# A change to a kernel

A Trainium2 kernel in raw Bass. Each change is traced through the code before it is run; then its result is given, and at the end why.

## The inputs

From the reference program:

~~~python
kernel_name = 'mk_seq_preln_d2_jaxref_r4_a6b921'
~~~

The reference program's inputs, by name, type and shape:

~~~text
L0_attn_X: float32 [2, 2048, 256]
L0_attn_Wq: float32 [256, 256]
L0_attn_Wv: float32 [256, 256]
L0_attn_q_norm_w: float32 [16, 16]
L0_attn_v_norm_w: float32 [16, 16]
L0_ffn_Wg: float32 [16, 256]
L0_ffn_bg: float32 [16]
L0_ffn_Wgu: float32 [16, 256, 512]
L0_ffn_bgu: float32 [16, 512]
L0_ffn_Wd: float32 [16, 256, 256]
L0_ffn_bd: float32 [16, 256]
L1_attn_w_down_q: float32 [128, 256]
L1_attn_w_down_kv: float32 [128, 256]
L1_attn_w_up_q: float32 [1024, 128]
L1_attn_w_up_k: float32 [1024, 128]
L1_attn_w_up_v: float32 [1024, 128]
L1_attn_w_out: float32 [256, 1024]
L1_attn_ln_scale: float32 [256]
L1_attn_ln_bias: float32 [256]
L1_ffn_gate_w: float32 [64, 256]
L1_ffn_w_gate: float32 [64, 192, 256]
L1_ffn_w_up: float32 [64, 192, 256]
L1_ffn_w_down: float32 [64, 256, 192]
~~~

## The kernel

This version passes the check below. Parts that the changes do not touch are left out, as marked.

~~~python
import numpy as np
import concourse.bass as bass
from concourse import mybir
from contextlib import ExitStack
F32 = mybir.dt.float32
F32R = mybir.dt.float32r
BF16 = mybir.dt.bfloat16
U32 = mybir.dt.uint32
ACT = mybir.ActivationFunctionType
ALU = mybir.AluOpType
X = mybir.AxisListType.X
B, L, D = 2, 2048, 256
# ... lines 13 to 18 left out
H, DH = 16, 64
PAIRS = B * H // 2
QB = 512
NQB = L // QB
# ... lines 23 to 68 left out
class Chain:
    def __init__(self, eng, sem):
        self.eng, self.sem, self.base, self.n = eng, sem, 0, 0
    def __call__(self, ins):
        self.n += 1
        ins.then_inc(self.sem, 1)
        self.eng.wait_ge(self.sem, self.base + self.n)
    def begin(self, base):
        self.base, self.n = base, 0
# ... lines 78 to 91 left out
class Kernel:
# ... lines 93 to 156 left out
    def linear_attention(self):
# ... lines 158 to 163 left out
        with ctx:
# ... lines 165 to 350 left out
            def _(dve):
# ... lines 352 to 355 left out
                dve.tensor_copy(self.tri[:], self.const("before")).then_inc(s["fixed"], 1)
# ... lines 357 to 404 left out
                def choose(q):
# ... lines 406 to 411 left out
                    for k in range(K):
                        dve.tensor_tensor(entry[:, q % 2, :, k, 1], top[:, :, k], top[:, :, 1 - k], ALU.subtract)
# ... lines 414 to 436 left out
                def split_biases():
# ... lines 438 to 440 left out
                    part(dve.tensor_tensor(brest, bsrc, bpart[:, 0], ALU.subtract))
                    part(dve.tensor_copy(bpart[:, 1], brest))
                    part(dve.tensor_tensor(bsrc, brest, bpart[:, 1], ALU.subtract))
# ... lines 444 to 494 left out
                link(dve.tensor_tensor(off[:], endt[:], ntl[:], ALU.subtract))
# ... lines 496 to 505 left out
                link(dve.tensor_tensor(tbeg, tiles, tbeg, ALU.subtract))
# ... lines 507 to 950 left out
    def project(self):
# ... lines 952 to 960 left out
        with ctx:
# ... lines 962 to 1044 left out
            def _(dve):
# ... lines 1046 to 1072 left out
                def down(c, w):
                    dve.wait_ge(s["ch_ready"], 2 * c + w + 1)
                    dve.tensor_tensor(cl[:, c % 2, w], down_at[w][:], ch[:, c % 2, w].bitcast(F32), ALU.subtract)\
# ... lines 1076 to 1087 left out
                for w in range(3):
                    dve.tensor_tensor(wl[:, w], self.wup[:, w], wh[:, w].bitcast(F32), ALU.subtract).then_inc(s["wl_ready"], 1)
# ... lines 1090 to 1103 left out
            def _(pool):
                for n in range(NC * 2 * G):
# ... lines 1106 to 1108 left out
                    pool.tensor_tensor(rot[:, n % RR, 0], t1[:, n % 2, 0], t2[:, n % 2, 1], ALU.subtract)\
# ... lines 1110 to 1227 left out
    def softmax_attention(self):
        nc = self.nc
        SLOTS = NQB * KC // 2
        PER = SLOTS // NQB
        PAHEAD = PER + 5
        HEADS = B * H
# ... lines 1234 to 1236 left out
        SUMS = PER - 1
        NX = 2 * PER - SUMS
        TAIL = 3
        ctx, sb, ps, sem = self.scope("at")
        with ctx:
# ... lines 1242 to 1246 left out
            cut = sb("cut", [P, 2, QB], U32)
# ... lines 1248 to 1256 left out
            mx = sb("mx", [P, 2, 2 * PER])
            mg = sb("mg", [P, NQB])
            mh = sb("mh", [P, NQB, NQB], F32R)
            ml = sb("ml", [P, NQB, NQB], F32R)
# ... lines 1261 to 1272 left out
            names = ("turns raw0 raw1 kq0 kq1 v0 v1 fixed cut_ready low_ready low0 low1 u_full u_max mg_ready nm_ready "
# ... lines 1274 to 1281 left out
            def sums_before(n):
                return n // PER * SUMS + sum(own_product(c) is None for c in range(2 * (n % PER)))
# ... lines 1284 to 1287 left out
            def maxima_at(base, j):
                if base == 0 and j < PAHEAD and j % 3 > 0:
# ... lines 1290 to 1292 left out
            def _(sp):
# ... lines 1294 to 1310 left out
                def rows(pr, hh, qb):
                    sp.wait_ge(s["nm_ready"], pr * (2 * NQB) + (hh * NQB + qb + 1))
                    stand_alone(sp, s["turns"])
                    at = slice(qb * QB, (qb + 1) * QB)
                    for r, src in ((MROW, mh), (MROW + 1, ml)):
                        sp.dma_start(q2[hh][r:r + 1, at].bitcast(F32), src[:, qb].bitcast(F32)).then_inc(s[f"row{qb}"], 16)
                def low_rows(block_):
                    sp.wait_ge(s["o_ready"], block_ + 3)
                    if block_ > 1:
                        sp.wait_ge(s["o_added"], block_ - 1)
                    sp.dma_start(o_lo[1:DH, block_ % 2], o_all[DH + 1:P, block_ % 2]).then_inc(s[f"o{block_ % 2}_low"], 16)
# ... lines 1322 to 1328 left out
                def head(pr, hh, first, last):
# ... lines 1330 to 1335 left out
                    for qb in range(NQB):
                        block_ = (2 * pr + hh) * NQB + qb
                        if block_ > 0:
                            low_rows(block_ - 1)
# ... lines 1340 to 1343 left out
                        if block_ > 0:
                            store_o((block_ - 1) // (2 * NQB), (block_ - 1) // NQB % 2, (block_ - 1) % NQB)
# ... lines 1346 to 1364 left out
                        head(pr, hh, False, False)
                        ahead(pr, hh)
                        if pr * 2 + hh == H:
                            for ob in range(2):
                                sp.wait_ge(s[f"o{ob}_out"], 32 + 64 * H)
                            sp.dma_start(dn[:], self.heads_flat(self.den, 0)).then_inc(s["den"], 16)
                        if pr * 2 + hh == H + 2:
                            sp.wait_ge(s["recip"], 3)
                            for part, src in ((0, rh), (1, rl)):
                                sp.dma_start(self.heads_flat(self.rden[part], 0), src[:].bitcast(F32)).then_inc(s["rden"], 16)
                head(PAIRS - 1, 0, False, False)
                head(PAIRS - 1, 1, False, True)
                low_rows(HEADS * NQB - 1)
                store_o(PAIRS - 1, 1, NQB - 1)
                for ob in range(2):
                    sp.wait_ge(s[f"o{ob}_out"], 32 + 32 * HEADS * NQB // 2)
                sp.wait_ge(s["rden"], 32)
            @block.gpsimd
            def _(pool):
                link = Chain(pool, s["fixed"])
                link(pool.memset(va[:, :, :, DH:DH + 1].bitcast(F32), 1.0))
                link(pool.memset(vx[:].bitcast(F32), 0.0))
                link(pool.memset(first[:].bitcast(F32), 0.0))
                link(pool.memset(first[:, 0:1].bitcast(F32), 1.0))
                link(pool.memset(o_lo[:], 0.0))
                for i in range(2):
                    link(pool.memset(k2[i][MROW:MROW + 2, :].bitcast(F32), -1.0))
                VQ = KC // NQB
                def split_values(g, hh, half, i):
                    if i == 0:
                        pool.wait_ge(s[f"v{hh}"], half * 16 + 16)
                        if g > 0:
                            pool.wait_ge(s["pv_done"], g * SLOTS + (NP - SLOTS))
                    at = slice(i * VQ, (i + 1) * VQ)
                    pool.tensor_copy(va[:, hh, at, 0:DH], vf[:, hh, at]).then_inc(s["vh_ready"], 1)
                def low_values(g, hh, i):
                    pool.wait_ge(s["vh_ready"], g * NQB + (i + 1))
                    at = slice(i * VQ, (i + 1) * VQ)
                    pool.tensor_tensor(va[:, hh, at, DH + 1:], vf[:, hh, at, 1:], va[:, hh, at, 1:DH].bitcast(F32), ALU.subtract)\
                        .then_inc(s["v_split"], 1)
                def first_column(g, hh):
                    if g > 1:
                        pool.wait_ge(s["sums"], TAIL + (g - 1) * NQB * SUMS)
                    pool.wait_ge(s["vh_ready"], g * NQB + NQB)
                    pool.tensor_tensor(vl0[:, hh].unsqueeze(2), vf[:, hh, :, 0:1], va[:, hh, :, 0:1].bitcast(F32), ALU.subtract)\
                        .then_inc(s["vl0_ready"], 1)
                def own_products(g, hh):
                    pool.wait_ge(s["vl0_ready"], g + 1)
                    pool.tensor_copy(vx[:, hh, 0:NX - 1, 0:1], vl0[:, hh, 1::2].unsqueeze(2)).then_inc(s["vx_ready"], 1)
                    pool.tensor_copy(vx[:, hh, NX - 1:, 0:1], vl0[:, hh, KC - 2:KC - 1].unsqueeze(2)).then_inc(s["vx_ready"], 1)
                def take_low(base, hh, i):
                    pool.wait_ge(s["cut_ready"], base * NQB + (i + 1))
                    pool.wait_ge(s[f"low{i % 2}"], base * 64 + 32 * (i // 2))
                    pool.tensor_tensor(low[:, i % 2], raw[hh][:, i * QB:(i + 1) * QB].bitcast(F32),
                                       cut[:, i % 2].bitcast(F32), ALU.subtract).then_inc(s["low_ready"], 1)
                def first_sums(g, hh, n):
                    qb, c2 = n // PER, n % PER
                    if n == 0:
                        pool.wait_ge(s["vl0_ready"], g + 1)
                    pool.wait_ge(s["p_ready"], g * SLOTS + (n + 1))
                    for j in range(2):
                        c = 2 * c2 + j
                        if own_product(c) is not None:
                            continue
                        p = ph[:, n % NP, j * QB:(j + 1) * QB].bitcast(F32)
                        low0 = vl0[:, hh, c:c + 1].broadcast_to([P, QB])
                        done = g * NQB * SUMS + sums_before(n) + j
                        scaled = (g * NQB + qb) * (SUMS - 1) + c // 2
                        if done > 0:
                            pool.wait_ge(s["sums"], TAIL + done)
                        if c == 0:
                            pool.tensor_tensor(acc[:], p, low0, ALU.mult).then_inc(s["sums"], 1)
                            continue
                        add = part[:, scaled % 2]
                        pool.tensor_tensor(add, p, low0, ALU.mult).then_inc(s["scaled"], 1)
                        pool.wait_ge(s["scaled"], scaled)
                        if c < KC - 4:
                            to = acc[:]
                        else:
                            if g * NQB + qb > 1:
# ... lines 1445 to 1450 stand in the diff
                def head(pr, hh, prepare):
# ... lines 1452 to 1457 stand in the diff
                            continue
                        i = n - 8
                        if 0 <= i < 2 * NQB and i % 2 == 0:
                            take_low(nxt, 1 - hh, i // 2)
                        i = n - SLOTS // 2
                        if 0 <= i < 2 * NQB:
                            if i % 2 == 0:
                                split_values(nxt, 1 - hh, pr + hh, i // 2)
                            else:
                                low_values(nxt, 1 - hh, i // 2)
                        if i == 2 * NQB:
# ... lines 1469 to 1474 stand in the diff
                first_column(0, 0)
                own_products(0, 0)
                for pr in range(PAIRS - 1):
                    head(pr, 0, True)
                    head(pr, 1, True)
                head(PAIRS - 1, 0, True)
                head(PAIRS - 1, 1, False)
                whole(HEADS - 1, NQB - 1)
            @block.vector
            def _(dve):
                def cut_low(base, hh, half, i):
                    if i == 0:
                        loaded(dve, "raw", hh, half, 32)
                    if base > 0:
                        dve.wait_ge(s["low_ready"], base * NQB + (i - 1))
                    dve.tensor_scalar(cut[:, i % 2], raw[hh][:, i * QB:(i + 1) * QB].bitcast(U32), KEEP, None,
                                      ALU.bitwise_and).then_inc(s["cut_ready"], 1)
                def take_low(base, hh, i):
                    dve.wait_ge(s["cut_ready"], base * NQB + (i + 1))
                    if i > 1:
                        dve.wait_ge(s[f"low{i % 2}"], 32 * (i // 2))
                    dve.tensor_tensor(low[:, i % 2], raw[hh][:, i * QB:(i + 1) * QB].bitcast(F32),
                                      cut[:, i % 2].bitcast(F32), ALU.subtract).then_inc(s["low_ready"], 1)
                def maxima(base, hh, j):
                    qb, i = j // PER, j % PER
                    dve.wait_ge(s["u_full"], base * SLOTS + (j + 1))
                    dve.tensor_reduce(mx[:, qb % 2, 2 * i:2 * i + 2], maxima_at(base, j)[:, 0:2], X, ALU.max).then_inc(s["u_max"], 1)
                def stabilisers(base, hh, j):
                    qb = j // PER
                    dve.wait_ge(s["u_max"], base * SLOTS + (j + 1))
                    every = mx[:, qb % 2].rearrange("p (t k) -> p t k", k=4)
                    if base * NQB + qb > 0:
                        dve.wait_ge(s["nm_ready"], base * NQB + qb)
                    dve.tensor_reduce(mg[:], every, X, ALU.max).then_inc(s["mg_ready"], 1)
# ... lines 1509 to 1516 stand in the diff
                    if n >= NP or not isinstance(g, int) or g > 0:
                        dve.wait_ge(s["pv_done"], g * SLOTS + (n + 1))
                    dve.tensor_tensor(pl[:, n % NP], ps_s[:, n % 2], ph[:, n % NP].bitcast(F32), ALU.subtract)\
                        .then_inc(s["pl_ready"], 1)
                def head(pr, hh, prepare):
                    g = pr * 2 + hh
                    nxt = pr * 2 + (hh + 1)
                    for n in range(SLOTS):
                        if n + 1 < SLOTS or prepare:
                            low_part(g, n + 1)
                        i = n - 7
                        cutting = prepare and 0 <= i < 2 * NQB and i % 2 == 0
                        if cutting:
                            cut_low(nxt, 1 - hh, pr + hh, i // 2)
                        j = n + PAHEAD
                        if j < SLOTS:
                            maxima(g, hh, j)
                        elif prepare:
                            maxima(nxt, 1 - hh, j - SLOTS)
                        if g == H + 1 and n in (20, 22, 24):
                            reciprocals((n - 20) // 2)
                        if j % PER == PER - 1:
                            if j < SLOTS:
                                stabilisers(g, hh, j)
                            elif prepare:
                                stabilisers(nxt, 1 - hh, j - SLOTS)
                def reciprocals(step):
                    if step == 0:
                        dve.wait_ge(s["den"], 16)
                        dve.reciprocal(rd[:], dn[:]).then_inc(s["recip"], 1)
                        return
                    dve.wait_ge(s["recip"], step)
                    if step == 1:
                        dve.tensor_copy(rh[:], rd[:]).then_inc(s["recip"], 1)
                    else:
                        dve.tensor_tensor(rl[:], rd[:], rh[:].bitcast(F32), ALU.subtract).then_inc(s["recip"], 1)
                dve.wait_ge(s["fixed"], 7)
                for i in range(NQB):
                    cut_low(0, 0, 0, i)
                    take_low(0, 0, i)
                for j in range(PAHEAD):
                    maxima(0, 0, j)
                    if j % PER == PER - 1:
                        stabilisers(0, 0, j)
                low_part(0, 0)
                for pr in range(PAIRS - 1):
                    head(pr, 0, True)
                    head(pr, 1, True)
                head(PAIRS - 1, 0, True)
                head(PAIRS - 1, 1, False)
            @block.scalar
            def _(act):
                act.sem_inc(s["pv_done"], NP)
                act.sem_inc(s["sums"], TAIL)
                act.sem_inc(s["o_ready"], 2)
                act.sem_inc(s["o0_out"], 32)
                act.sem_inc(s["o1_out"], 32)
                def output(g, qb):
                    act.wait_ge(s["fold_done"], g * NQB + qb + 1)
                    act.wait_ge(s[f"o{qb % 2}_out"], g * 64 + (32 * (qb // 2) + 32))
                    act.activation(o_all[:, qb % 2], ps_v[:, qb % 2], ACT.Copy).then_inc(s["o_ready"], 1)
                def pair(pr):
                    for n in range(2 * SLOTS):
                        act.wait_ge(s["s_full"], pr * (2 * SLOTS) + (n + 1))
                        act.wait_ge(s["pv_done"], pr * (2 * SLOTS) + (n + 1))
                        act.wait_ge(s["sums"], TAIL + pr * (2 * NQB * SUMS) + sums_before(n - NP + 1))
                        act.activation(ph[:, n % NP], ps_s[:, n % 2], ACT.Exp, scale=DH ** -0.5)\
                            .then_inc(s["p_ready"], 1)
                        act.wait_ge(s["p_ready"], pr * (2 * SLOTS) + (n + 1))
                        act.activation(ps_s[:, n % 2], ps_s[:, n % 2], ACT.Exp, scale=DH ** -0.5)\
                            .then_inc(s["pf_ready"], 1)
                        if n % PER == 2 and n > PER:
                            output(pr * 2 + (n - PER) // SLOTS, (n - PER) % SLOTS // PER)
                        elif n == 2 and pr > 0:
                            output(pr * 2 - 1, NQB - 1)
                for pr in range(PAIRS):
                    pair(pr)
                output(HEADS - 1, NQB - 1)
            @block.tensor
            def _(pe):
                pe.wait_ge(s["fixed"], 7)
                def products(base, hh, half, j):
                    qb, i = j // PER, j % PER
                    if j == 0:
                        loaded(pe, "kq", hh, half, 64)
                        for b in range(2):
                            pe.wait_ge(s[f"low{b}"], base * 64 + 64)
                    if base == 0 and j < PAHEAD:
                        if j > 2:
                            pe.wait_ge(s["u_max"], j - 2)
                    else:
                        pe.wait_ge(s["u_max"], base * SLOTS + j)
                    tile = q1[hh][:, qb * QB:(qb + 1) * QB].rearrange("d (p t) -> d t p", t=NQB)[:, i // 2]
                    for w in range(2):
                        kb = i % 2 * 2 + w
                        m = pe.matmul(maxima_at(base, j)[:, w], tile, k1[hh][:, kb * QB:(kb + 1) * QB],
                                      start=True, stop=True)
                    m.then_inc(s["u_full"], 1)
                def scores(g, hh, half, n, j):
                    if n >= SLOTS:
                        g, half, hh, n = g + 1, half + hh, 1 - hh, n - SLOTS
                    qb, c2 = n // PER, n % PER
# ... lines 1619 to 1630 left out
                def values(g, hh, n, j):
                    qb, c2 = n // PER, n % PER
# ... lines 1633 to 1647 left out
                def fold(block_):
                    pe.wait_ge(s["sums"], TAIL + (block_ + 1) * SUMS)
                    pe.matmul(ps_v[:, block_ % 2], first[:], accr[:, block_ % 2], start=False, stop=True).then_inc(s["fold_done"], 1)
                def head(pr, hh, prepare):
                    g, nxt = pr * 2 + hh, pr * 2 + (hh + 1)
                    for n in range(SLOTS):
# ... lines 1654 to 1657 left out
                        if n % PER == 0 and g * NQB + n // PER > 0:
                            fold(g * NQB + n // PER - 1)
# ... lines 1660 to 1676 left out
                fold(HEADS * NQB - 1)
    def output_projection(self):
# ... lines 1679 to 1689 left out
        with ctx:
# ... lines 1691 to 1796 left out
            def _(dve):
# ... lines 1798 to 1825 left out
                def chosen(c):
# ... lines 1827 to 1831 left out
                    dve.tensor_tensor(below[:], ps_l[:, :, 0:E1], top[:, :, 0:1].broadcast_to([P, TC, E1]), ALU.subtract)\
# ... lines 1833 to 1864 left out
                dve.tensor_tensor(rl[:], rd[:], rh[:].bitcast(F32), ALU.subtract).then_inc(s["low_ready"], 1)
# ... lines 1866 to 2207 left out
~~~

## The check

Each version is built for the chip and then run in the instruction-level simulator with its race detector on. The run must end, and the outputs must be finite and agree with the reference within bounds. A version can fail by a data race, a semaphore race, a deadlock, NaN or inf, wrong values, a read of memory that it has not written, or a refusal by the build. The simulator fills memory that was never written with NaN and refuses most reads of bytes that still belong to an earlier tile.

## Change 1, to the kernel above

~~~diff
--- before.py
+++ after.py
@@ -1445,6 +1445,10 @@
                                 pool.wait_ge(s["fold_done"], g * NQB + qb - 1)
                             to = accr[:, qb % 2]
                         pool.tensor_tensor(to, acc[:], add, ALU.add).then_inc(s["sums"], 1)
+                def low_stabilisers(block_):
+                    pool.wait_ge(s["mg_ready"], 2 * (block_ + 1))
+                    pool.tensor_tensor(ml[:, block_ % NQB], mg[:], mh[:, block_ % NQB].bitcast(F32), ALU.subtract)\
+                        .then_inc(s["nm_ready"], 1)
                 def whole(g, qb):
                     pool.wait_ge(s[f"o{qb % 2}_low"], 16 * ((g * NQB + qb) // 2 + 1))
                     pool.tensor_tensor(o_st[:, qb % 2], o_lo[:, qb % 2], o_all[0:DH, qb % 2], ALU.add).then_inc(s["o_added"], 1)
@@ -1452,6 +1456,8 @@
                     g, nxt = pr * 2 + hh, pr * 2 + (hh + 1)
                     for n in range(SLOTS):
                         first_sums(g, hh, n)
+                        if n % PER == 2 and g * NQB + n // PER + 2 < HEADS * NQB:
+                            low_stabilisers(g * NQB + n // PER + 2)
                         if n % PER == 5 and g * NQB + n // PER > 0:
                             whole((g * NQB + n // PER - 1) // NQB, (n // PER - 1) % NQB)
                         if not prepare:
@@ -1469,6 +1475,7 @@
                             first_column(nxt, 1 - hh)
                         if i == 2 * NQB + 1:
                             own_products(nxt, 1 - hh)
+                low_stabilisers(0)
                 for i in range(NQB):
                     split_values(0, 0, 0, i)
                     low_values(0, 0, i)
@@ -1509,8 +1516,6 @@
                     if base > 0:
                         dve.wait_ge(s[f"row{qb}"], base * 32)
                     dve.tensor_reduce(mh[:, qb], every, X, ALU.max).then_inc(s["mg_ready"], 1)
-                    dve.wait_ge(s["mg_ready"], 2 * (base * NQB + (qb + 1)))
-                    dve.tensor_tensor(ml[:, qb], mg[:], mh[:, qb].bitcast(F32), ALU.subtract).then_inc(s["nm_ready"], 1)
                 def low_part(g, n):
                     dve.wait_ge(s["p_ready"], g * SLOTS + (n + 1))
                     dve.wait_ge(s["pf_ready"], g * SLOTS + (n + 1))
~~~

### Trace

1. The diff in order.
- Hunk 1 adds Pool `low_stabilisers(block_)`. It waits on `mg_ready`, reads `mg` and `mh[:, block_ % NQB]`, writes `ml[:, block_ % NQB]` and increments `nm_ready`.
- Hunk 2 calls it in Pool `head` when `n % PER == 2`, with block `g * NQB + n // PER + 2`, bounded by `HEADS * NQB`.
- Hunk 3 calls `low_stabilisers(0)` before Pool's first `split_values`.
- Hunk 4 removes from DVE `stabilisers` the wait `mg_ready >= 2 * (base * NQB + (qb + 1))` and the subtract into `ml` that incremented `nm_ready`.

2. Constants. `L // QB` gives NQB = 4. `mx` has 2 * PER columns, and `rearrange("p (t k) -> p t k", k=4)` reduces them into `mg` of NQB columns, so 2 * PER / 4 = 4 and PER = 8. Then SLOTS = 32, PAHEAD = 13, HEADS = 32, and there are 128 blocks.

3. Hunk 1, operands. `mg`, `mh` and `ml` come from `sb(...)`, so they are in SBUF, which GpSimd may use; nothing is in PSUM. Shapes are [P, NQB] on all three. Subtract of fp32 views into an F32R output is the same form as the removed line, and Pool's printed `va` subtract shows such a form on this engine. No legality fault is visible here.

4. Does Pool read `mg` and `mh` only after both are written? DVE increments `mg_ready` once after each reduce, so block b ends at 2(b+1), and Pool waits for exactly that. Could `mg` be overwritten under Pool's read? DVE keeps `dve.wait_ge(s["nm_ready"], base * NQB + qb)` before the next `mg` reduce, and this now waits for Pool's increment. That closes it, provided every block gets one Pool call.

5. Could `ml[:, qb]` be overwritten while the row DMA of the previous head still reads it? DVE waits `row{qb} >= base * 32` before the `mh` reduce, and Pool waits for that reduce through `mg_ready`. The order is carried across. The SP reader waits `nm_ready`, which follows both `mh` and `ml`. For `mx`, the removed self-wait is covered before the half is reused, since the intervening stabiliser waits for the preceding block's `nm_ready`.

6. Hunk 3: can `low_stabilisers(0)` block the start? Pool has issued its seven `fixed` links first (va, vx, two for `first`, o_lo, two for k2), which is what DVE and PE wait for. DVE does `cut_low` and its own `take_low` for i = 0..3, then `maxima` for j = 0..12, with `stabilisers(0, 0, 7)` raising `mg_ready` to 2. The first products need low, not `va`. Pool passes and `nm_ready` becomes 1. No cycle at this call.

7. Which blocks does DVE produce? In `head`, j = n + 13, and `j % PER == PER - 1` holds for n = 2, 10, 18, 26. That gives j = 15, 23, 31, 39, which are blocks g*4 + 1, + 2, + 3 and + 4. So DVE at n = 2 of head 0 handles block 1.

8. Which blocks does Pool handle? The prologue takes block 0. Head 0 at n = 2 takes 0 + 0 + 2 = 2, n = 10 takes 3, n = 18 takes 4, n = 26 takes 5. Head 1 begins at 4 + 2 = 6. In the last head, g = 31, n = 2 gives 126, n = 10 gives 127, and n = 18 gives 128, which the bound stops. Is block 1 called anywhere? The prologue has only `low_stabilisers(0)` and the loop starts at 2, so block 1 has no call.

9. Running the counters. After block 0, `mg_ready` = 2 and `nm_ready` = 1. DVE at n = 2 passes `nm_ready >= 1` for block 1 and, once its reduces finish, `mg_ready` = 4. Pool at n = 2 runs `pool.wait_ge(s["mg_ready"], 2 * (block_ + 1))` with block_ = 2, so it needs 6. `mg_ready` reaches 6 only after `stabilisers` for block 2 at DVE n = 10, and that begins with `nm_ready >= 2`. The only printed increment of `nm_ready` is now Pool's, and its second comes after that blocked wait. Pool needs 6 from DVE, and DVE needs 2 from Pool.

10. Could another increment break the cycle? ACT's printed priming covers `pv_done`, `sums`, `o_ready`, `o0_out` and `o1_out`, not `nm_ready`. An unseen priming would already have upset the passing count, where SP's `rows` waits `nm_ready` for block index + 1. SP's rows for block 1 also need `nm_ready >= 2`, so the scores of block 1 lack their rows, and DVE may stop even before n = 10.

11. Weighing. Steps 4 to 6 show sound ordering for blocks that are called. The skipped block 1 creates a wait cycle on every schedule in head 0, before any wrong `ml` row can be consumed. The forecast is a hang: Pool held at `mg_ready >= 6`, with DVE and SP short of `nm_ready` 2.

Verdict before the run: it deadlocks (chance of passing: 2 in 100).

### Result

The version deadlocked.

~~~text
DeadlockException: Deadlock detected!
simulate(): machine quiescent with 43 timeline(s) still parked — deadlock:
  core 0 I-17514: parked on SemWait { wait: SyncWait { sync_type: semaphore, id: 115, ant_name: Some("at_nm_ready"), wait_mode: sem_ge_imm, wait_value: Some(2), wait_reg: None }, receive_overhead_ns: 0 }
  core 0 I-19800: parked on SemWait { wait: SyncWait { sync_type: semaphore, id: 114, ant_name: Some("at_mg_ready"), wait_mode: sem_ge_imm, wait_value: Some(6), wait_reg: None }, receive_overhead_ns: 35 }
  core 0 I-25882: parked on SemWait { wait: SyncWait { sync_type: semaphore, id: 121, ant_name: Some("at_p_ready"), wait_mode: sem_ge_imm, wait_value: Some(8), wait_reg: None }, receive_overhead_ns: 11 }
  core 0 I-32923: parked on SemWait { wait: SyncWait { sync_type: semaphore, id: 128, ant_name: Some("at_sums"), wait_mode: sem_ge_imm, wait_value: Some(7), wait_reg: None }, receive_overhead_ns: 8 }
  core 0 I-39546: parked on SemWait { wait: SyncWait { sync_type: semaphore, id: 117, ant_name: Some("at_row1"), wait_mode: sem_ge_imm, wait_value: Some(32), wait_reg: None }, receive_overhead_ns: 29 }
[cut]
~~~

## Trying a fix

Step 8 found it: block 1 has no call. I-19800 is Pool's `at_mg_ready` wait for 6, block 2; I-17514 wants `at_nm_ready` 2, block 1's increment. Both `+ 2` offsets must become `+ 1`; a prologue call for block 1 would leave Pool waiting too early.

~~~diff
--- before.py
+++ after.py
@@ -1457,6 +1457,6 @@
                     for n in range(SLOTS):
                         first_sums(g, hh, n)
-                        if n % PER == 2 and g * NQB + n // PER + 2 < HEADS * NQB:
-                            low_stabilisers(g * NQB + n // PER + 2)
+                        if n % PER == 2 and g * NQB + n // PER + 1 < HEADS * NQB:
+                            low_stabilisers(g * NQB + n // PER + 1)
                         if n % PER == 5 and g * NQB + n // PER > 0:
                             whole((g * NQB + n // PER - 1) // NQB, (n // PER - 1) % NQB)
~~~

Pool then takes blocks 1 to 127 in the same slots n = 2, 10, 18, 26 in which DVE makes them, and the bound stops 128, which DVE does not make. Pool's sums for n are issued before its wait, so ACT can feed DVE that slot. The main risk is a cycle through left-out SP or PE lines. The buffers stay ordered through `nm_ready`, so that risk is small. Chance of passing: 90 in 100.

The patched version passed the check.

The pass confirms that the called blocks now match those DVE produces; the patched version was not run on a chip. The patch cures the fault and keeps the move to Pool. Two reasons in the forecast fall short. "ACT can feed DVE that slot" is not enough: DVE's `low_part(g, n + 1)` needs slot n + 1. ACT's `sums` wait for that slot counts only Pool's slots before n + 2 - NP, which Pool has already issued; the value of NP stands in left-out lines. "The buffers stay ordered through `nm_ready`": that guards `mg`, while reuse of `mh` and `ml` rests on DVE's `row{qb}` wait.

## Why change 1 failed

The deciding rule comes from the code: every counted wait needs enough increments that can be reached without first passing that wait. Before the change, DVE did each block's subtract and `nm_ready` increment inside `stabilisers`, so no block was skipped. A chip would hang too, since the waits are unsatisfiable; not run there.

The trace in hindsight. The verdict of a deadlock was right. Step 8 decided it, and step 9 gave Pool's wait for 6, as the message prints.

Step 11 is false in "DVE and SP short of `nm_ready` 2": the message shows `p_ready` still below 8, and DVE must pass `p_ready` >= 8 in `low_part(0, 7)` at n = 6 before it can reach its own `nm_ready` >= 2 wait at n = 10. The parked `nm_ready` >= 2 wait is therefore SP's, for the rows of block 1. Step 9 followed the n = 10 cycle and left out the ACT link: ACT likely waits for `sums` >= 7, TAIL 3 plus 4 sums, which the blocked Pool has to supply.

Step 10 partly rested on unseen lines about priming; the parked `nm_ready` >= 2 settles that doubt.

To carry over. When per-block work moves to another engine's loop, list the block indices from prologue and loop on both sides, first and last, and check that each block is handled once and that its inputs do not depend on the mover's own later work.
